# A change to a kernel

A Trainium2 kernel in raw Bass. Each change is traced through the code before it is run; then its result is given, and at the end why.

## The inputs

The reference program's inputs, by name, type and shape:

~~~text
x: float32 [8, 128, 256]
ctx_512: float32 [8, 128, 64]
g_xattn: float32 [2]
g_ffn: float32 [2]
L0_ffn_w_gate_up: float32 [1408, 256]
L0_ffn_w_down: float32 [256, 704]
L1_xattn_Wq: float32 [2048, 256]
L1_xattn_w_kc_q: float32 [16, 128, 192]
L1_xattn_w_kc_kv: float32 [16, 128, 64]
L1_xattn_W_qr: float32 [16, 192, 64]
L1_xattn_W_kr: float32 [16, 64, 64]
L1_xattn_Wo: float32 [256, 2048]
L1_ffn_w_up_q: int32 [1024, 256]
L1_ffn_w_up_scale: float32 [1024, 4]
L1_ffn_b_up: float32 [1024]
L1_ffn_w_up_lora_a: float32 [256, 16]
L1_ffn_w_up_lora_b: float32 [16, 1024]
L1_ffn_w_down_q: int32 [256, 1024]
L1_ffn_w_down_scale: float32 [256, 16]
L1_ffn_b_down: float32 [256]
L1_ffn_w_down_lora_a: float32 [1024, 16]
L1_ffn_w_down_lora_b: float32 [16, 256]
~~~

## The kernel

This version passes the check below. Parts that the changes do not touch are left out, as marked.

~~~python
from contextlib import ExitStack
import concourse.bass as bass
import numpy as np
from concourse import mybir
ACT = mybir.ActivationFunctionType
ALU = mybir.AluOpType
X = mybir.AxisListType.X
F32 = mybir.dt.float32
BF16 = mybir.dt.bfloat16
I32 = mybir.dt.int32
P = 128
NB, S, D = 8, 128, 256
DC = D // P
CTX = 64
LN_EPS = 1e-5
HD, KV, G = 8, 8, 4
KP = KV // 2
# ... lines 18 to 22 left out
FI = 704
FO = 2 * FI
OC = FO // P
IC = (FI + P - 1) // P
ILAST = FI - (IC - 1) * P
QMAX = 127.0
MAGIC = 1.5 * 2.0 ** 23
QEPS = 1e-8
H1, DCQ, R = 16, 192, 64
HP = H1 // 2
QT = 4
PT2 = HP // QT
CW = 3 * P
FH = 1024
HC = FH // P
LR = 16
BLK = 64
def stacked_ffn_attention_kernel(nc, x, ctx_kv, g_xattn, g_ffn, w1, w2, wq, kcq, kckv, wqr_t, wkr_t, wo_t,
                                 upq_t, ups_t, b_up, up_a_t, up_b, dnq_t, dns_t, b_dn, dn_a_t, dn_b,
                                 ident_in, cosq, sinq, cosk, sink, out):
    with ExitStack() as stack:
        def sb(name, shape, dt=F32):
            return stack.enter_context(nc.sbuf_tensor(name, shape, dt))
        def psum(name):
            return stack.enter_context(nc.psum_tensor(name, [P, 1024], F32))
        def sem(name):
            return stack.enter_context(nc.semaphore(name))
        PA = [psum("PA0"), psum("PA1")]
        PB = [psum("PB0"), psum("PB1")]
        PAb = [t[:, :].bitcast(BF16) for t in PA]
        PBb = [t[:, :].bitcast(BF16) for t in PB]
        ident = sb("ident", [P, P])
        ident_b = sb("ident_b", [P, P], BF16)
        onesf = sb("onesf", [P, P])
        ones_b = sb("ones_b", [P, P], BF16)
        neghalf = sb("neghalf", [P, 1])
        gx = sb("gx", [P, 2])
        gf = sb("gf", [P, 2])
        tx = sb("tx", [P, 2])
        tf = sb("tf", [P, 2])
        ck = sb("ck", [P, CTX])
        sk = sb("sk", [P, CTX])
        W1T = sb("W1T", [P, DC, FO], BF16)
        w1s_b = sb("w1s_b", [P, FO])
        W2T = sb("W2T", [P, IC, D], BF16)
        w2s_b = sb("w2s_b", [P, D])
        WC = sb("WC", [P, DC, HP * CW])
        M = sb("M", [P, 2, HP, 4, 64])
        N2 = sb("N2", [P, HP, D])
        WU = sb("WU", [P, DC, FH])
        WD = sb("WD", [P, HC, D])
        b3 = sb("b3", [P, FH + D], BF16)
# ... lines 75 to 79 left out
        area1 = take(9216)
# ... lines 81 to 87 left out
        w1_in = area1[:, 0:2816].rearrange("p (c d) -> p c d", c=OC)
        w1q = area1[:, 2816:4224].bitcast(BF16).rearrange("p (c d) -> p c d", c=OC)
        w2_in = area1[:, 4224:5632].rearrange("p (c d) -> p c d", c=2)
        w2q = area1[:, 5632:6336].bitcast(BF16).rearrange("p (c d) -> p c d", c=2)
        diag = area1[:, 6336:8000].rearrange("p (c d) -> p c d", c=OC + 2)
# ... lines 93 to 98 stand in the diff
        fold = [take(4096), take(4096)]
        late = [0]
        def share():
# ... lines 102 to 108 stand in the diff
        xT3 = rest[:, 1024:1408].rearrange("p (c s) -> p c s", s=P)
        xT4 = rest[:, 1408:1664].rearrange("p (c s) -> p c s", s=P)
        hqT = rest[:, 1664:2048].bitcast(BF16).rearrange("p (c s) -> p c s", s=P)
        xqT = rest[:, 2048:2176].bitcast(BF16).rearrange("p (c s) -> p c s", s=P)
        hq = rest[:, 2176:2528].bitcast(BF16)
        xq = rest[:, 2528:2656].bitcast(BF16)
# ... lines 115 to 120 stand in the diff
        ld_b = small[64:64 + LR, FH:FH + D]
        x0 = sb("x0", [P, D])
        xr = sb("xr", [P, D])
        ctx0 = sb("ctx0", [P, CTX])
        xh1 = sb("xh1", [P, HQ, HD])
# ... lines 126 to 145 left out
        nm1 = sb("nm1", [P, 8, H1], BF16)
        mT1 = sb("mT1", [3 * H1, P], BF16)
        rs1 = sb("rs1", [P, H1])
        w1c = sb("w1c", [P, 3, OC])
        w2c = sb("w2c", [P, 3, 2])
        st = [sb(f"st{n}", [P, 7]) for n in range(4)]
        mv = [sb(f"mv{n}", [P, 2]) for n in range(4)]
# ... lines 153 to 159 stand in the diff
        pool_setup, dve_setup, gates_ready = sem("pool_setup"), sem("dve_setup"), sem("gates_ready")
# ... lines 161 to 167 stand in the diff
        k_part, sk_ready, v_ready = many("k_part", 4), sem("sk_ready"), sem("v_ready")
        qT_full, kT_full, qst_ready, kst_ready = sem("qT_full"), sem("kT_full"), sem("qst_ready"), sem("kst_ready")
        s0_full, max0_done = many("s0_full", KP), many("max0_done", KP)
        nm0_ready, mT0_full, mT0_ready = sem("nm0_ready"), sem("mT0_full"), sem("mT0_ready")
        s0T_full, exp0_done = many("s0T_full", KP), many("exp0_done", KP)
        pv0_full, ot_ready, oT_full = sem("pv0_full"), sem("ot_ready"), sem("oT_full")
        x1_ready = sem("x1_ready")
        xq_ready = sem("xq_ready")
        xqT_full, xqT_ready, gate_full, up_full = sem("xqT_full"), sem("xqT_ready"), sem("gate_full"), sem("up_full")
        gs_ready, us_ready, th_ready = sem("gs_ready"), sem("us_ready"), sem("th_ready")
        hq_ready = sem("hq_ready")
        hqT_full, hqT_ready, dn0_full = sem("hqT_full"), sem("hqT_ready"), sem("dn0_full")
# ... lines 180 to 189 left out
        up1_full, h2T_ready, y_full, y_ready = many("up1_full", 2), many("h2T_ready", 2), sem("y_full"), sem("y_ready")
# ... lines 191 to 210 left out
        def heads_in(hg):
            a = fold[hg // 2][:, (hg % 2) * 1792:(hg % 2 + 1) * 1792]
# ... lines 213 to 219 stand in the diff
        def pairs(tile):
            return tile[:, 0:PT2 * CW].rearrange("p (a c) -> p a c", a=PT2)
# ... lines 222 to 266 stand in the diff
                for u in used:
                    wait(sp, u, value(sp, n))
                sp.dma_start(dst[:], batch(dram, n)).then_inc(s, 16)
            def maxima0(n):
                wait(sp, mT0_ready, value(sp, n + 1))
                for e in range(2):
                    sp.dma_start(Qst[64 * e + KROWS:64 * e + MROWS, :, :], mT0[48 * e:48 * e + 48, :]).then_inc(l_mrow0, 16)
# ... lines 274 to 285 stand in the diff
            def step(i, a, f, q):
                load(xr, x, i, l_xr, x1_ready)
                load(ctx1, ctx_kv, i, l_ctx1, kr_ready)
                if q:
                    load(x0, x, i + 2, l_x0, sq_ready)
                if a:
                    maxima0(i + 1)
                if q:
                    load(ctx0, ctx_kv, i + 2, l_ctx0, v_ready, sk_ready)
                maxima1(i)
            schedule_q(sp, before, step, lambda: None)
        @block.gpsimd
        def _(pool):
            nc.gpsimd.memset(ones_b[:], 1.0).then_inc(pool_setup, 1)
            nc.gpsimd.memset(onesf[:], 1.0).then_inc(pool_setup, 1)
            nc.gpsimd.memset(neghalf[:], -0.5).then_inc(pool_setup, 1)
            nc.gpsimd.memset(Sq[:, :, KROWS:64], 0.0).then_inc(pool_setup, 1)
            nc.gpsimd.memset(Sk[:, :, MROWS:64], 0.0).then_inc(pool_setup, 1)
            nc.gpsimd.memset(Sk[:, :, KROWS:MROWS], 1.0).then_inc(pool_setup, 1)
# ... lines 305 to 313 stand in the diff
            slots = Sk[:, :, 0:KROWS].rearrange("p k (a b d) -> p k a b d", a=2, b=3)
            cv = ctx0[:].rearrange("p (k d) -> p k d", d=HD)
            twice = [P, KV, 2, HD]
            one = onesf[:, 0:KV * HD].rearrange("p (k d) -> p k d", d=HD)
            one2 = onesf[:].rearrange("p (k b d) -> p k b d", b=2, d=HD)
            def keys0(n):
                t, v = value(pool, n), value(pool, n + 1)
                wait(pool, l_ctx0, value(pool, 16 * n + 16))
                wait(pool, kT_full, t)
                nc.gpsimd.tensor_tensor(slots[:, :, :, 0, :], cv.unsqueeze(2).broadcast_to(twice), one2, ALU.mult).then_inc(k_part[0], 1)
                nc.gpsimd.tensor_tensor(slots[:, :, 1, 2, :], cv, one, ALU.mult)
                wait(pool, k_part[0], v)
                nc.gpsimd.tensor_tensor(rk1[:], cv, slots[:, :, 0, 0, :], ALU.subtract).then_inc(k_part[1], 1)
                wait(pool, k_part[1], v)
                nc.gpsimd.tensor_tensor(slots[:, :, :, 1, :], rk1[:].unsqueeze(2).broadcast_to(twice), one2, ALU.mult).then_inc(k_part[2], 1)
                wait(pool, k_part[2], v)
                nc.gpsimd.tensor_tensor(rk2[:], rk1[:], slots[:, :, 0, 1, :], ALU.subtract).then_inc(k_part[3], 1)
                wait(pool, k_part[3], v)
                nc.gpsimd.tensor_tensor(slots[:, :, 0, 2, :], rk2[:], one, ALU.mult).then_inc(sk_ready, 1)
            def values0(n):
                wait(pool, pv0_full, value(pool, n))
                nc.gpsimd.tensor_tensor(Vaug[:, :, 0:HD], cv, one, ALU.mult).then_inc(v_ready, 1)
            def keys1(n):
                v = value(pool, n + 1)
                wait(pool, l_ctx1, value(pool, 16 * n + 16))
                nc.gpsimd.tensor_tensor(kt1[:], ctx1[:], ck[:], ALU.mult).then_inc(kr_part[0], 1)
                nc.gpsimd.tensor_tensor(kt2[:, 0:32], ctx1[:, 32:64], sk[:, 0:32], ALU.mult)
                nc.gpsimd.tensor_tensor(kt2[:, 32:64], ctx1[:, 0:32], sk[:, 32:64], ALU.mult).then_inc(kr_part[1], 1)
                wait(pool, kr_part[0], v)
                wait(pool, kr_part[1], v)
                wait(pool, pv1_full[1], value(pool, n))
# ... lines 345 to 355 stand in the diff
                keys1(i)
                if f:
                    power(3, u)
                power(2, v)
                if q:
                    power(0, x)
                    keys0(i + 2)
                    values0(i + 2)
# ... lines 364 to 391 stand in the diff
                nc.scalar.copy(dst[:, :, 0, :], src[:, :, 0, :])
# ... lines 393 to 400 stand in the diff
            def queries0(v):
                wait(act, qT_full, v)
                nc.scalar.copy(Qst, PAb[0][:, 0:2048].rearrange("p (b s) -> p b s", s=P)).then_inc(qst_ready, 1)
            def maxima0(v):
                wait(act, mT0_full, v)
                nc.scalar.copy(mT0[:], PAb[0][0:3 * HQ, 0:P]).then_inc(mT0_ready, 1)
            def exp0(v, kp):
                wait(act, s0T_full[kp], v)
                nc.scalar.activation(PT[:, kp, :], PA[(kp + 1) % 2][:], ACT.Exp, scale=SC0).then_inc(exp0_done[kp], 1)
# ... lines 410 to 418 left out
            def hidden0(v):
                wait(act, hqT_full, v)
                nc.scalar.copy(hqT[:, 0:IC - 1, :], PBb[0][:, 1024:1024 + (IC - 1) * P].rearrange("p (c s) -> p c s", s=P))
                nc.scalar.copy(hqT[0:ILAST, IC - 1, :], PBb[0][0:ILAST, 1024 + (IC - 1) * P:1024 + IC * P]).then_inc(hqT_ready, 1)
# ... lines 423 to 438 left out
            def ffn_tokens1(v):
                wait(act, xT4_full, v)
                nc.scalar.copy(xT4, PB[0][:, 512:512 + DC * P].rearrange("p (c s) -> p c s", s=P)).then_inc(xT4_ready, 1)
            def relu1(v, half):
                wait(act, up1_full[half], v)
                nc.scalar.activation(h2T[:, 4 * half:4 * half + 4, :],
                                     PB[1][:, 512 * half:512 * half + 512].rearrange("p (c s) -> p c s", s=P),
                                     ACT.Relu).then_inc(h2T_ready[half], 1)
            def batch(dram, n):
                return (dram[n] if isinstance(n, int) else dram[bass.ds(n, 1)].rearrange("b s d -> (b s) d"))
            def store(n):
# ... lines 450 to 463 stand in the diff
                tokens0(v)
                if f:
                    contexts1(u)
                tanh0(v)
                if a:
                    keys0(w)
                hidden0(v)
                if a:
                    queries0(w)
                if f:
                    ffn_tokens1(u)
                    relu1(u, 0)
                tokens1(v)
                if f:
                    relu1(u, 1)
                queries1(v, 0)
                queries1(v, 1)
                queries1(v, 2)
                if a:
                    maxima0(w)
                queries1(v, 3)
                if a:
                    for kp in range(KP):
                        exp0(w, kp)
                maxima1(v)
                if f:
                    store(i - 1)
# ... lines 491 to 498 left out
            schedule(act, before, step, after)
            act.wait_ge(stored, 16 * (NB + 1))
# ... lines 501 to 541 stand in the diff
                nc.vector.tensor_copy(dst[:, :, 0, :], src[:, :, 0, :])
# ... lines 543 to 566 stand in the diff
                wait(dve, dve_link, linked[0] + linked[1])
            def normalise(n, v, src, parts):
                y0, ve, a, b, y1 = rv[n][:, 1:2], rv[n][:, 0:1], rv[n][:, 2:3], rv[n][:, 3:4], rv[n][:, 4:5]
                link(nc.vector.bn_stats(st[n][:, 0:6], src))
                nc.vector.memset(st[n][:, 6:7], 0.0)
                link(nc.vector.bn_aggr(mv[n][:], st[n][:, 0:6]))
                nc.vector.tensor_scalar(ve, mv[n][:, 1:2], LN_EPS, None, ALU.add).then_inc(ln_ve[n], 1)
# ... lines 574 to 606 left out
            def maxima0(v):
                for kp in range(KP):
                    wait(dve, max0_done[kp], v)
                mx, r1, r2 = (t[:].rearrange("p (e h) -> p e h", e=2) for t in (mx0, mr1, mr2))
                minus_parts(mx, lambda c: nm0[:, :, c, :], r1, r2, nm0_ready)
# ... lines 612 to 631 left out
            def hidden0(v):
                wait(dve, gate_full, v)
                nc.vector.scalar_tensor_tensor(gs, PA[0][:, 0:FI], qx[:, 1:2], w1s_b[:, 0:FI], ALU.mult, ALU.mult).then_inc(gs_ready, 1)
                wait(dve, up_full, v)
                nc.vector.scalar_tensor_tensor(us, PA[1][:, 0:FI], qx[:, 3:4], w1s_b[:, FI:FO], ALU.mult, ALU.mult).then_inc(us_ready, 1)
                wait(dve, gs_ready, v)
                wait(dve, us_ready, v)
                link(nc.vector.tensor_tensor(gu, gs, us, ALU.mult))
                wait(dve, th_ready, v)
                link(nc.vector.scalar_tensor_tensor(hm, th, 1.0, gu, ALU.add, ALU.mult))
                scale_of(hm, qh)
                link(nc.vector.tensor_scalar(us, hm, qh[:, 2:3], MAGIC, ALU.mult, ALU.add))
                nc.vector.tensor_scalar(hq, us, MAGIC, None, ALU.subtract).then_inc(hq_ready, 1)
# ... lines 645 to 669 left out
            def contexts1(v, e):
# ... lines 671 to 673 left out
                nc.vector.tensor_tensor(cx.rearrange("p (a e) c -> p a e c", e=2)[:, :, e, :], o[:, :, 0:CTX],
                                        rs1[:, e * HP:(e + 1) * HP].unsqueeze(2).broadcast_to([P, HP, CTX]),
                                        ALU.mult).then_inc(cx_ready[e], 1)
            def residual2(v):
                wait(dve, y_ready, v)
                wait(dve, o1_full, v)
                nc.vector.scalar_tensor_tensor(x3, PB[1][:, 0:D], tx[:, 1:2], x2, ALU.mult, ALU.add).then_inc(x3_ready, 1)
# ... lines 681 to 683 left out
            def result(v):
                wait(dve, y_full, v)
                wait(dve, stored, value(dve, 16 * v))
# ... lines 687 to 696 stand in the diff
            def step(i, a, f, q):
# ... lines 698 to 700 left out
                    linked[0] = value(dve, first + (i - 1) * LINKS)
# ... lines 702 to 707 stand in the diff
                hidden0(v)
# ... lines 709 to 740 left out
            schedule_q(dve, before, step, after)
        @block.tensor
# ... lines 743 to 769 stand in the diff
                    if hg:
                        pe.wait_ge(fold_taken[c], hg)
# ... lines 772 to 779 stand in the diff
                    for a in range(4):
                        p = pg * 4 + a
                        q0 = p * CW
                        o = PB[cs][:, a * 256:(a + 1) * 256]
                        k0, k1 = wkrT[r, 2 * p * R:(2 * p + 1) * R], wkrT[r, (2 * p + 1) * R:(2 * p + 2) * R]
                        mm(o[:, 0:64], wqrT[r, q0:q0 + P], k0)
                        mm(o[0:64, 64:128], wqrT[r, q0 + P:q0 + 192], k0)
# ... lines 787 to 814 stand in the diff
                wait(pe, sk_ready, v)
                for b in range(KP):
                    ins = nc.tensor.transpose(PAb[1][:, 1024 + b * P:1024 + (b + 1) * P], Sk[:, 2 * b:2 * b + 2, :].rearrange("p h c -> p (h c)"),
                                              ident_b[:])
                ins.then_inc(kT_full, 1)
                wait(pe, sq_ready, v)
# ... lines 821 to 837 left out
            def maxima0(v):
                wait(pe, nm0_ready, v)
                nc.tensor.transpose(PAb[0][0:3 * HQ, 0:P], nm0[:].rearrange("p e c h -> p (e c h)"), ident_b[:]).then_inc(mT0_full, 1)
# ... lines 841 to 850 left out
            def values0(v):
                wait(pe, v_ready, v)
                wait(pe, exp0_done[2], v)
                wait(pe, exp0_done[3], v)
                for k in range(KV):
                    j = 32 * (k % 4)
                    ins = mm(PA[1][j:j + 32, (k // 4) * 512:(k // 4 + 1) * 512], Vaug[:, k, :], PT[:, k // 2, (k % 2) * 512:(k % 2 + 1) * 512])
                ins.then_inc(pv0_full, 1)
# ... lines 859 to 868 left out
            def gate_up0(v):
                wait(pe, xqT_ready, v)
                for half, full in ((0, gate_full), (1, up_full)):
                    for a, b in ((0, 512), (512, FI)):
# ... lines 873 to 880 stand in the diff
                ins.then_inc(hqT_full, 1)
            def down0(v):
                wait(pe, hqT_ready, v)
                for c in range(IC):
# ... lines 885 to 963 left out
            def up1(v, half):
# ... lines 965 to 971 left out
                ins.then_inc(up1_full[half], 1)
            def down1(v, half, after_scores):
# ... lines 974 to 979 left out
                for k in range(4 * half, 4 * half + 4):
                    mm(y, h2T[:, k, :], WD[:, k, :], k == 0, False)
# ... lines 982 to 999 stand in the diff
                    values1(u, 1)
# ... lines 1001 to 1004 left out
                if a:
# ... lines 1006 to 1012 stand in the diff
                if f:
# ... lines 1014 to 1065 left out
def rope_constants():
    sin, cos = rope_table(S, DCQ)
    half = DCQ // 2
# ... lines 1069 to 1075 left out
def kernel(x, ctx_512, g_xattn, g_ffn, L0_ffn_w_gate_up, L0_ffn_w_down, L1_xattn_Wq, L1_xattn_w_kc_q, L1_xattn_w_kc_kv,
# ... lines 1077 to 1083 left out
    half = DCQ // 2
    wqr_swapped = np.concatenate([wqr[:, half:], wqr[:, :half]], axis=1)
    cosq, sinq, cosk, sink = rope_constants()
# ... lines 1087 to 1106 left out
~~~

## The check

Each version is built for the chip and then run in the instruction-level simulator with its race detector on. The run must end, and the outputs must be finite and agree with the reference within bounds. A version can fail by a data race, a semaphore race, a deadlock, NaN or inf, wrong values, a read of memory that it has not written, or a refusal by the build. The simulator fills memory that was never written with NaN and refuses most reads of bytes that still belong to an earlier tile. The race detector takes semaphore waits and drains, with what follows from them, as order. Queue order serves between TensorE's matmuls and transposes, except in the row-tile case below; on another engine it does not order a compute instruction's write after an earlier compute instruction's read, whatever the distance. It also counts as data races, when nothing orders them, two engines on one PSUM bank and 32-partition quadrant, reads included; two matmuls from different row tiles of one tiling mode into one bank and quadrant; and two Pool instructions in which different Q7 cores both read or both write the same 16 partitions, the cores being counted from each operand's start partition. A wait on an engine's compute instruction covers its earlier compute instructions. Most reads of SBUF or PSUM bytes last written under another tensor's name are refused, padding included.

## Change 1, to the kernel above

~~~diff
--- before.py
+++ after.py
@@ -93,6 +93,7 @@
         area0 = take(7168)
         PT = area0[:, 0:4096].rearrange("p (k c) -> p k c", k=KP)
         OT = area0[:, 4096:5120].rearrange("p (k c) -> p k c", k=2)
+        rq1, rq2 = (area0[:, 4096 + i * D:4096 + (i + 1) * D].rearrange("p (h d) -> p h d", d=HD) for i in range(2))
         Sq = area0[:, 5120:6144].bitcast(BF16).rearrange("p (h c) -> p h c", h=HQ)
         Qst = area0[:, 6144:7168].bitcast(BF16).rearrange("p (b s) -> p b s", b=KP * G)
         gs, us, th, gu, hm = (area0[:, i * FI:(i + 1) * FI] for i in range(5))
@@ -102,7 +103,6 @@
             late[0] += D
             return fold[0][:, late[0] - D:late[0]]
         at0, x1, xh2, xqm, dn0, x2, xh3, x3, xh4, yo = (share() for _ in range(10))
-        rq1, rq2 = (share().rearrange("p (h d) -> p h d", d=HD) for _ in range(2))
         cq, sq = fold[0][:, 3072:3072 + CW], fold[0][:, 3072 + CW:3072 + 2 * CW]
         rest = fold[1]
         Mrow = rest[:, 0:1024].bitcast(BF16).rearrange("p (h s) -> p h s", h=H1)
@@ -115,6 +115,7 @@
         small = take(1920)
         b_in = small[0:3, 0:FH + D]
         bs = small[0:3, FH + D:].bitcast(BF16)
+        b_part = sb("b_part", [3, FH + D], BF16)
         lu_a = small[32:32 + LR, 0:D]
         lu_b = small[32:32 + LR, D:D + FH]
         ld_a = small[64:64 + LR, 0:FH]
@@ -153,7 +154,7 @@
         rv = [sb(f"rv{n}", [P, 5]) for n in range(4)]
         def many(name, n):
             return [sem(f"{name}{i}") for i in range(n)]
-        l_const, l_w1, l_w2, l_small = sem("l_const"), sem("l_w1"), sem("l_w2"), sem("l_small")
+        l_ident, l_const, l_w1, l_w2, l_small = sem("l_ident"), sem("l_const"), sem("l_w1"), sem("l_w2"), sem("l_small")
         l_heads, l_rope, l_out, l_up, l_dn = many("l_heads", 4), sem("l_rope"), many("l_out", 2), sem("l_up"), sem("l_dn")
         l_x0, l_xr, l_tables, l_ctx0, l_ctx1, l_mrow0, l_mrow1, stored = (sem("l_x0"), sem("l_xr"), sem("l_tables"), sem("l_ctx0"), sem("l_ctx1"), sem("l_mrow0"),
                                                           sem("l_mrow1"), sem("stored"))
@@ -161,7 +162,7 @@
         w1q_ready, w2q_ready, diag_ready = sem("w1q_ready"), sem("w2q_ready"), sem("diag_ready")
         ffn0_full, ffn0_taken = sem("ffn0_full"), sem("ffn0_taken")
         fold_full, fold_taken, fold_lora = many("fold_full", 2), many("fold_taken", 2), sem("fold_lora")
-        lora_added = sem("lora_added")
+        lora_added, bias_link = sem("lora_added"), sem("bias_link")
         ln_ve, ln_pow = many("ln_ve", 4), many("ln_pow", 4)
         dve_link = sem("dve_link")
         sq_ready = sem("sq_ready")
@@ -213,7 +214,7 @@
             return (a[:, 0:1024].rearrange("p (h d) -> p h d", h=4), a[:, 1024:1792].rearrange("p (h q) -> p h q", h=4))
         wqrT, wkrT = fold[0][:, 0:HP * CW], fold[0][:, HP * CW:HP * CW + H1 * R]
         def out_in(c):
-            a = fold[1 - c]
+            a = area1[:, 4096 + c * 2560:4096 + (c + 1) * 2560]
             return (a[:, 0:2048].rearrange("p (h d) -> p h d", h=8), a[:, 2048:2560].rearrange("p (h d) -> p h d", h=8))
         upq, ups = fold[1][:, 0:2048].bitcast(I32), fold[1][:, 2048:4096]
         dnq, dns = fold[0][:, 0:2048].bitcast(I32), fold[0][:, 2048:4096]
@@ -222,45 +223,6 @@
         block = stack.enter_context(nc.Block())
         @block.sync
         def _(sp):
-            for dst, src in ((ident, ident_in), (ck, cosk), (sk, sink)):
-                sp.dma_start(dst[:], src).then_inc(l_const, 16)
-            for dst, src in ((gx, g_xattn), (gf, g_ffn)):
-                sp.dma_start(dst[:], src.partition_broadcast(P)).then_inc(l_const, 16)
-            sp.dma_start(w1_in, w1.rearrange("(c p) d -> p c d", p=P)).then_inc(l_w1, 16)
-            sp.dma_start(w2_in, w2.rearrange("(c p) d -> p c d", p=P)).then_inc(l_w2, 16)
-            for hg in range(4):
-                a, b = heads_in(hg)
-                sp.dma_start(a, wq[hg * 512:(hg + 1) * 512, :].rearrange("(h k) d -> k h d", k=P)).then_inc(l_heads[hg], 16)
-                sp.dma_start(b, kcq[hg * 4:(hg + 1) * 4].rearrange("h k q -> k h q")).then_inc(l_heads[hg], 16)
-            for dst, src in ((lu_a, up_a_t), (lu_b, up_b), (ld_a, dn_a_t), (ld_b, dn_b)):
-                sp.dma_start(dst, src).then_inc(l_small, 16)
-            sp.dma_start(b_in[:, 0:FH], b_up.partition_broadcast(3)).then_inc(l_small, 16)
-            sp.dma_start(b_in[:, FH:FH + D], b_dn.partition_broadcast(3)).then_inc(l_small, 16)
-            sp.wait_ge(fold_full[0], 2)
-            sp.wait_ge(fold_full[1], 2)
-            sp.dma_start(wqrT, wqr_t).then_inc(l_rope, 16)
-            sp.dma_start(wkrT[0:64, :], wkr_t).then_inc(l_rope, 16)
-            sp.dma_start(wkrT[64:128, :], wkr_t).then_inc(l_rope, 16)
-            def load_out(c):
-                a, b = out_in(c)
-                sp.dma_start(a, wo_t[:, c * 8:(c + 1) * 8, :]).then_inc(l_out[c], 16)
-                sp.dma_start(b, kckv[c * 8:(c + 1) * 8].rearrange("h k q -> k h q")).then_inc(l_out[c], 16)
-            sp.wait_ge(fold_full[0], 4)
-            sp.wait_ge(fold_full[1], 4)
-            load_out(0)
-            sp.wait_ge(fold_full[0], 6)
-            sp.wait_ge(fold_full[1], 6)
-            load_out(1)
-            sp.wait_ge(fold_full[0], 7)
-            sp.dma_start(upq.rearrange("p (c h) -> p c h", c=DC), upq_t.rearrange("(c p) h -> p c h", p=P)).then_inc(l_up, 16)
-            for blk in range(D // BLK):
-                sp.dma_start(ups[(blk % 2) * BLK:(blk % 2 + 1) * BLK, (blk // 2) * FH:(blk // 2 + 1) * FH],
-                             ups_t[blk].partition_broadcast(BLK)).then_inc(l_up, 16)
-            sp.wait_ge(fold_full[1], 7)
-            sp.dma_start(dnq.rearrange("p (c d) -> p c d", c=HC), dnq_t.rearrange("(c p) d -> p c d", p=P)).then_inc(l_dn, 16)
-            for b in range(2):
-                sp.dma_start(dns[b * BLK:(b + 1) * BLK, :].rearrange("p (c d) -> p c d", c=HC),
-                             dns_t.rearrange("(c b) d -> b c d", b=2)[b].partition_broadcast(BLK)).then_inc(l_dn, 16)
             def batch(dram, n):
                 return (dram[n] if isinstance(n, int) else dram[bass.ds(n, 1)].rearrange("b s d -> (b s) d"))
             def load(dst, dram, n, s, *used):
@@ -274,12 +236,53 @@
             def maxima1(n):
                 wait(sp, mT1_ready, value(sp, n + 1))
                 sp.dma_start(Mrow[0:3, :, :], mT1[:]).then_inc(l_mrow1, 16)
+            def load_heads(hg):
+                a, b = heads_in(hg)
+                sp.dma_start(a, wq[hg * 512:(hg + 1) * 512, :].rearrange("(h k) d -> k h d", k=P)).then_inc(l_heads[hg], 16)
+                sp.dma_start(b, kcq[hg * 4:(hg + 1) * 4].rearrange("h k q -> k h q")).then_inc(l_heads[hg], 16)
+            def folded(n):
+                sp.wait_ge(fold_full[0], n)
+                sp.wait_ge(fold_full[1], n)
             def before():
                 load(x0, x, 0, l_x0)
                 load(ctx0, ctx_kv, 0, l_ctx0)
+                sp.dma_start(ident[:], ident_in).then_inc(l_ident, 16)
+                load_heads(0)
+                sp.dma_start(w1_in, w1.rearrange("(c p) d -> p c d", p=P)).then_inc(l_w1, 16)
+                load_heads(1)
+                for dst, src in ((ck, cosk), (sk, sink)):
+                    sp.dma_start(dst[:], src).then_inc(l_const, 16)
+                for dst, src in ((gx, g_xattn), (gf, g_ffn)):
+                    sp.dma_start(dst[:], src.partition_broadcast(P)).then_inc(l_const, 16)
+                load_heads(2)
                 load(x0, x, 1, l_x0, sq_ready)
+                load_heads(3)
+                sp.dma_start(w2_in, w2.rearrange("(c p) d -> p c d", p=P)).then_inc(l_w2, 16)
+                folded(2)
+                sp.dma_start(wqrT, wqr_t).then_inc(l_rope, 16)
+                sp.dma_start(wkrT[0:64, :], wkr_t).then_inc(l_rope, 16)
+                sp.dma_start(wkrT[64:128, :], wkr_t).then_inc(l_rope, 16)
+                maxima0(0)
                 load(ctx0, ctx_kv, 1, l_ctx0, v_ready, sk_ready)
-                maxima0(0)
+                for dst, src in ((lu_a, up_a_t), (lu_b, up_b), (ld_a, dn_a_t), (ld_b, dn_b)):
+                    sp.dma_start(dst, src).then_inc(l_small, 16)
+                sp.dma_start(b_in[:, 0:FH], b_up.partition_broadcast(3)).then_inc(l_small, 16)
+                sp.dma_start(b_in[:, FH:FH + D], b_dn.partition_broadcast(3)).then_inc(l_small, 16)
+                folded(4)
+                sp.dma_start(upq.rearrange("p (c h) -> p c h", c=DC), upq_t.rearrange("(c p) h -> p c h", p=P)).then_inc(l_up, 16)
+                for blk in range(D // BLK):
+                    sp.dma_start(ups[(blk % 2) * BLK:(blk % 2 + 1) * BLK, (blk // 2) * FH:(blk // 2 + 1) * FH],
+                                 ups_t[blk].partition_broadcast(BLK)).then_inc(l_up, 16)
+                folded(6)
+                sp.dma_start(dnq.rearrange("p (c d) -> p c d", c=HC), dnq_t.rearrange("(c p) d -> p c d", p=P)).then_inc(l_dn, 16)
+                for b in range(2):
+                    sp.dma_start(dns[b * BLK:(b + 1) * BLK, :].rearrange("p (c d) -> p c d", c=HC),
+                                 dns_t.rearrange("(c b) d -> b c d", b=2)[b].partition_broadcast(BLK)).then_inc(l_dn, 16)
+                sp.wait_ge(ffn0_full, 6)
+                for c in range(2):
+                    a, b = out_in(c)
+                    sp.dma_start(a, wo_t[:, c * 8:(c + 1) * 8, :]).then_inc(l_out[c], 16)
+                    sp.dma_start(b, kckv[c * 8:(c + 1) * 8].rearrange("h k q -> k h q")).then_inc(l_out[c], 16)
                 sp.wait_ge(lora_added, 4)
                 sp.dma_start(cq, cosq).then_inc(l_tables, 16)
                 sp.dma_start(sq, sinq).then_inc(l_tables, 16)
@@ -305,9 +308,6 @@
             nc.gpsimd.memset(Vaug[:, :, HD:HD + 1], 1.0).then_inc(pool_setup, 1)
             nc.gpsimd.memset(Vaug[:, :, HD + 1:32], 0.0).then_inc(pool_setup, 1)
             nc.gpsimd.memset(KR[:, 2 * CTX:2 * CTX + 1], 1.0).then_inc(pool_setup, 1)
-            nc.gpsimd.memset(b3[:], 0.0).then_inc(pool_setup, 1)
-            nc.gpsimd.memset(M[:], 0.0).then_inc(pool_setup, 1)
-            pool.wait_ge(l_const, 16 * 5)
             def power(n, v):
                 wait(pool, ln_ve[n], v)
                 nc.gpsimd.tensor_tensor(rv[n][:, 1:2], rv[n][:, 0:1], neghalf[:], ALU.pow).then_inc(ln_pow[n], 1)
@@ -345,11 +345,36 @@
                 nc.gpsimd.tensor_tensor(KR[:, 0:2 * CTX].rearrange("p (a c) -> p a c", a=2),
                                         kt1[:].unsqueeze(1).broadcast_to([P, 2, CTX]),
                                         kt2[:].unsqueeze(1).broadcast_to([P, 2, CTX]), ALU.add).then_inc(kr_ready, 1)
+            def biases():
+                n = FH + D
+                row, ones3 = b3[0:3, :], onesf[0:3, 0:1].broadcast_to([3, n])
+                def one_row(r):
+                    return ident[0:3, r:r + 1].broadcast_to([3, n])
+                steps = [0]
+                def link(ins):
+                    steps[0] += 1
+                    ins.then_inc(bias_link, 1)
+                    pool.wait_ge(bias_link, steps[0])
+                pool.wait_ge(l_small, 16 * 6)
+                link(nc.gpsimd.tensor_tensor(bs, b_in, ones3, ALU.mult))
+                link(nc.gpsimd.tensor_tensor(row, bs, one_row(0), ALU.mult))
+                for r in (1, 2):
+                    link(nc.gpsimd.tensor_tensor(b_in, b_in, bs, ALU.subtract))
+                    link(nc.gpsimd.tensor_tensor(bs, b_in, ones3, ALU.mult))
+                    link(nc.gpsimd.tensor_tensor(b_part[:], bs, one_row(r), ALU.mult))
+                    link(nc.gpsimd.tensor_tensor(row, row, b_part[:], ALU.add))
             def before():
-                for n in range(2):
-                    power(0, n + 1)
-                    keys0(n)
-                    values0(n)
+                power(0, 1)
+                keys0(0)
+                values0(0)
+                nc.gpsimd.memset(b3[:], 0.0).then_inc(pool_setup, 1)
+                nc.gpsimd.memset(M[:], 0.0).then_inc(pool_setup, 1)
+                pool.wait_ge(l_ident, 16)
+                pool.wait_ge(l_const, 16 * 4)
+                power(0, 2)
+                keys0(1)
+                biases()
+                values0(1)
             def step(i, a, f, q):
                 u, v, x = value(pool, i), value(pool, i + 1), value(pool, i + 3)
                 power(1, v)
@@ -364,28 +389,37 @@
             schedule_q(pool, before, step, lambda: power(3, NB))
         @block.scalar
         def _(act):
-            act.wait_ge(l_const, 16 * 5)
-            nc.scalar.activation(tx[:], gx[:], ACT.Tanh).then_inc(gates_ready, 1)
-            nc.scalar.activation(tf[:], gf[:], ACT.Tanh).then_inc(gates_ready, 1)
-            act.wait_ge(gates_ready, 2)
-            for c in range(DC):
-                act.wait_ge(ffn0_full, 1 + c)
-                nc.scalar.copy(W1T[:, c, :], PAb[c][:, 0:FO]).then_inc(ffn0_taken, 1)
-            act.wait_ge(ffn0_full, 3)
-            nc.scalar.copy(W2T[:, 0:IC - 1, :], PAb[0][:, 0:(IC - 1) * D].rearrange("p (c d) -> p c d", d=D))
-            nc.scalar.copy(W2T[0:ILAST, IC - 1, :], PAb[0][0:ILAST, (IC - 1) * D:IC * D]).then_inc(ffn0_taken, 1)
-            act.wait_ge(ffn0_full, 4)
-            nc.scalar.copy(w1s_b[:, 0:1024], PA[1][:]).then_inc(ffn0_taken, 1)
-            act.wait_ge(ffn0_full, 5)
-            nc.scalar.copy(w1s_b[:, 1024:FO], PA[0][:, 0:FO - 1024]).then_inc(ffn0_taken, 1)
-            act.wait_ge(ffn0_full, 6)
-            nc.scalar.activation(w2s_b[:], PA[1][:, 0:D], ACT.Copy, scale=tf[:, 0:1]).then_inc(ffn0_taken, 1)
-            for hg in range(4):
-                act.wait_ge(fold_full[0], hg + 1)
-                nc.scalar.copy(WC[:, 0, hg * 768:(hg + 1) * 768].rearrange("p (h q) -> p h q", h=4),
-                               PB[0][:].rearrange("p (h q) -> p h q", h=4)[:, :, 0:DCQ]).then_inc(fold_taken[0], 1)
-            act.wait_ge(pool_setup, 11)
-            for pg in range(2):
+            def gates():
+                act.wait_ge(l_const, 16 * 4)
+                nc.scalar.activation(tx[:], gx[:], ACT.Tanh).then_inc(gates_ready, 1)
+                nc.scalar.activation(tf[:], gf[:], ACT.Tanh).then_inc(gates_ready, 1)
+                act.wait_ge(gates_ready, 2)
+            def fold_heads(hg):
+                for c in range(DC):
+                    act.wait_ge(fold_full[c], hg + 1)
+                    nc.scalar.copy(WC[:, c, hg * 768:(hg + 1) * 768].rearrange("p (h q) -> p h q", h=4),
+                                   PB[c][:].rearrange("p (h q) -> p h q", h=4)[:, :, 0:DCQ]).then_inc(fold_taken[c], 1)
+            def scales0():
+                act.wait_ge(w1q_ready, 1)
+                act.wait_ge(w2q_ready, 1)
+                for k in range(OC + 2):
+                    sc = w1c[:, 1, k:k + 1] if k < OC else w2c[:, 1, k - OC:k - OC + 1]
+                    nc.scalar.activation(diag[:, k, :], ident[:], ACT.Copy, scale=sc).then_inc(diag_ready, 1)
+            def weights0():
+                for c in range(DC):
+                    act.wait_ge(ffn0_full, 1 + c)
+                    nc.scalar.copy(W1T[:, c, :], PAb[c][:, 0:FO]).then_inc(ffn0_taken, 1)
+                act.wait_ge(ffn0_full, 3)
+                nc.scalar.copy(W2T[:, 0:IC - 1, :], PAb[0][:, 0:(IC - 1) * D].rearrange("p (c d) -> p c d", d=D))
+                nc.scalar.copy(W2T[0:ILAST, IC - 1, :], PAb[0][0:ILAST, (IC - 1) * D:IC * D]).then_inc(ffn0_taken, 1)
+                act.wait_ge(ffn0_full, 4)
+                nc.scalar.copy(w1s_b[:, 0:1024], PA[1][:]).then_inc(ffn0_taken, 1)
+                act.wait_ge(ffn0_full, 5)
+                nc.scalar.copy(w1s_b[:, 1024:FO], PA[0][:, 0:FO - 1024]).then_inc(ffn0_taken, 1)
+                act.wait_ge(ffn0_full, 6)
+                nc.scalar.activation(w2s_b[:], PA[1][:, 0:D], ACT.Copy, scale=tf[:, 0:1]).then_inc(ffn0_taken, 1)
+            def fold_rope(pg):
+                act.wait_ge(pool_setup, 11)
                 act.wait_ge(fold_full[0], 5 + pg)
                 src = PB[0][:].rearrange("p (a k c) -> p a k c", a=4, k=4)
                 dst = M[:, 0, pg * 4:(pg + 1) * 4, :, :]
@@ -393,8 +427,9 @@
                 nc.scalar.copy(dst[:, :, 3, :], src[:, :, 3, :])
                 nc.scalar.copy(dst[0:64, :, 1, :], src[0:64, :, 1, :])
                 nc.scalar.copy(dst[64:128, :, 2, :], src[64:128, :, 2, :]).then_inc(fold_taken[0], 1)
-            act.wait_ge(fold_full[0], 7)
-            nc.scalar.copy(N2[:, 0:4, :], PB[0][:].rearrange("p (a d) -> p a d", a=4)).then_inc(fold_taken[0], 1)
+            def fold_out():
+                act.wait_ge(fold_full[0], 7)
+                nc.scalar.copy(N2[:, 0:4, :], PB[0][:].rearrange("p (a d) -> p a d", a=4)).then_inc(fold_taken[0], 1)
             def keys0(v):
                 wait(act, kT_full, v)
                 nc.scalar.copy(Kst[:], PAb[1][:, 1024:1024 + KP * P].rearrange("p (b s) -> p b s", s=P)).then_inc(kst_ready, 1)
@@ -450,14 +485,26 @@
                 wait(act, y_ready, value(act, n + 2))
                 act.dma_start(batch(out, n), yo).then_inc(stored, 16)
             def before():
+                fold_heads(0)
                 keys0(1)
                 queries0(1)
+                fold_heads(1)
+                fold_heads(2)
                 maxima0(1)
+                fold_heads(3)
                 for kp in range(KP):
                     exp0(1, kp)
+                gates()
+                fold_rope(0)
+                scales0()
+                weights0()
+                fold_rope(1)
+                act.wait_ge(sq_ready, 2)
             def step(i, a, f):
                 u, v, w = value(act, i), value(act, i + 1), value(act, i + 2)
                 outputs0(v)
+                if not f:
+                    fold_out()
                 if f:
                     exp1(u, 0)
                     exp1(u, 1)
@@ -501,41 +548,21 @@
         @block.vector
         def _(dve):
             setup = [0]
-            def step(ins):
+            def step_of_setup(ins):
                 setup[0] += 1
                 ins.then_inc(dve_setup, 1)
                 dve.wait_ge(dve_setup, setup[0])
+            def row_scales(w_in, c):
+                step_of_setup(nc.vector.tensor_reduce(c[:, 0, :], w_in, X, ALU.max, apply_absolute_value=True))
+                step_of_setup(nc.vector.tensor_scalar(c[:, 1, :], c[:, 0, :], 1.0 / QMAX, QEPS, ALU.mult, ALU.max))
+                step_of_setup(nc.vector.reciprocal(c[:, 2, :], c[:, 1, :]))
             def quantise(w_in, wq_out, c, n, ready):
-                step(nc.vector.tensor_reduce(c[:, 0, :], w_in, X, ALU.max, apply_absolute_value=True))
-                step(nc.vector.tensor_scalar(c[:, 1, :], c[:, 0, :], 1.0 / QMAX, QEPS, ALU.mult, ALU.max))
-                step(nc.vector.reciprocal(c[:, 2, :], c[:, 1, :]))
                 for k in range(n):
                     ins = nc.vector.tensor_scalar(w_in[:, k, :], w_in[:, k, :], c[:, 2, k:k + 1], MAGIC, ALU.mult, ALU.add)
-                step(ins)
+                step_of_setup(ins)
                 nc.vector.tensor_scalar(wq_out, w_in, MAGIC, None, ALU.subtract).then_inc(ready, 1)
-            dve.wait_ge(l_const, 16 * 5)
-            step(nc.vector.tensor_copy(ident_b[:], ident[:]))
-            dve.wait_ge(l_w1, 16)
-            quantise(w1_in, w1q, w1c, OC, w1q_ready)
-            dve.wait_ge(l_w2, 16)
-            quantise(w2_in, w2q, w2c, 2, w2q_ready)
-            for k in range(OC + 2):
-                sc = w1c[:, 1, k:k + 1] if k < OC else w2c[:, 1, k - OC:k - OC + 1]
-                nc.vector.tensor_scalar(diag[:, k, :], ident[:], sc, None, ALU.mult).then_inc(diag_ready, 1)
-            for hg in range(4):
-                dve.wait_ge(fold_full[1], hg + 1)
-                nc.vector.tensor_copy(WC[:, 1, hg * 768:(hg + 1) * 768].rearrange("p (h q) -> p h q", h=4),
-                                      PB[1][:].rearrange("p (h q) -> p h q", h=4)[:, :, 0:DCQ]).then_inc(fold_taken[1], 1)
-            dve.wait_ge(pool_setup, 11)
-            dve.wait_ge(l_small, 16 * 6)
-            row = b3[0:3, :]
-            step(nc.vector.tensor_copy(bs, b_in))
-            step(nc.vector.tensor_scalar(row, bs, ident[0:3, 0:1], None, ALU.mult))
-            for r in (1, 2):
-                step(nc.vector.tensor_tensor(b_in, b_in, bs, ALU.subtract))
-                step(nc.vector.tensor_copy(bs, b_in))
-                step(nc.vector.scalar_tensor_tensor(row, bs, ident[0:3, r:r + 1], row, ALU.mult, ALU.add))
-            for pg in range(2):
+            def fold_rope(pg):
+                dve.wait_ge(pool_setup, 11)
                 dve.wait_ge(fold_full[1], 5 + pg)
                 src = PB[1][:].rearrange("p (a k c) -> p a k c", a=4, k=4)
                 dst = M[:, 1, pg * 4:(pg + 1) * 4, :, :]
@@ -543,24 +570,28 @@
                 nc.vector.tensor_copy(dst[:, :, 3, :], src[:, :, 3, :])
                 nc.vector.tensor_copy(dst[0:64, :, 1, :], src[0:64, :, 1, :])
                 nc.vector.tensor_copy(dst[64:128, :, 2, :], src[64:128, :, 2, :]).then_inc(fold_taken[1], 1)
-            dve.wait_ge(fold_full[1], 7)
-            nc.vector.tensor_copy(N2[:, 4:8, :], PB[1][:].rearrange("p (a d) -> p a d", a=4)).then_inc(fold_taken[1], 1)
-            dve.wait_ge(l_up, 16 * 5)
-            step(nc.vector.scalar_tensor_tensor(WU[:].rearrange("p c h -> p (c h)"), upq, -7.5, ups, ALU.add, ALU.mult))
-            for c in range(DC):
-                dve.wait_ge(fold_lora, 1 + c)
-                nc.vector.tensor_tensor(WU[:, c, :], WU[:, c, :], PB[c][:], ALU.add).then_inc(lora_added, 1)
-            dve.wait_ge(l_dn, 16 * 3)
-            step(nc.vector.scalar_tensor_tensor(WD[:].rearrange("p c d -> p (c d)"), dnq, -7.5, dns, ALU.add, ALU.mult))
-            for c in range(2):
-                dve.wait_ge(fold_lora, 3 + c)
-                half = WD[:, 4 * c:4 * c + 4, :].rearrange("p c d -> p (c d)")
-                nc.vector.tensor_tensor(half, half, PB[c][:], ALU.add).then_inc(lora_added, 1)
-            step(nc.vector.memset(Mrow, 0.0))
-            nc.vector.memset(yo[:, 0:1], 0.0).then_inc(stored, 16)
-            nc.vector.memset(yo[:, 1:2], 0.0).then_inc(y_ready, 1)
-            step(nc.vector.memset(nm1[:, 3:8, :], 0.0))
-            dve.wait_ge(gates_ready, 2)
+            def fold_out():
+                dve.wait_ge(fold_full[1], 7)
+                nc.vector.tensor_copy(N2[:, 4:8, :], PB[1][:].rearrange("p (a d) -> p a d", a=4)).then_inc(fold_taken[1], 1)
+            def fold_up():
+                dve.wait_ge(l_up, 16 * 5)
+                step_of_setup(nc.vector.scalar_tensor_tensor(WU[:].rearrange("p c h -> p (c h)"), upq, -7.5, ups, ALU.add, ALU.mult))
+                for c in range(DC):
+                    dve.wait_ge(fold_lora, 1 + c)
+                    nc.vector.tensor_tensor(WU[:, c, :], WU[:, c, :], PB[c][:], ALU.add).then_inc(lora_added, 1)
+            def fold_down():
+                dve.wait_ge(l_dn, 16 * 3)
+                step_of_setup(nc.vector.scalar_tensor_tensor(WD[:].rearrange("p c d -> p (c d)"), dnq, -7.5, dns, ALU.add, ALU.mult))
+                for c in range(2):
+                    dve.wait_ge(fold_lora, 3 + c)
+                    half = WD[:, 4 * c:4 * c + 4, :].rearrange("p c d -> p (c d)")
+                    nc.vector.tensor_tensor(half, half, PB[c][:], ALU.add).then_inc(lora_added, 1)
+            def clear():
+                step_of_setup(nc.vector.memset(Mrow, 0.0))
+                step_of_setup(nc.vector.memset(nm1[:, 3:8, :], 0.0))
+                nc.vector.memset(yo[:, 0:1], 0.0).then_inc(stored, 16)
+                nc.vector.memset(yo[:, 1:2], 0.0).then_inc(y_ready, 1)
+                dve.wait_ge(gates_ready, 2)
             def link(ins):
                 linked[1] += 1
                 ins.then_inc(dve_link, 1)
@@ -687,10 +718,23 @@
                 nc.vector.scalar_tensor_tensor(yo, PB[1][:, 512:512 + D], tf[:, 1:2], x3, ALU.mult, ALU.add).then_inc(y_ready, 1)
             def before():
                 queries0(1)
+                dve.wait_ge(l_ident, 16)
+                step_of_setup(nc.vector.tensor_copy(ident_b[:], ident[:]))
+                dve.wait_ge(l_w1, 16)
+                row_scales(w1_in, w1c)
                 for kp in range(KP):
                     maximum0(1, kp)
                 maxima0(1)
+                quantise(w1_in, w1q, w1c, OC, w1q_ready)
+                dve.wait_ge(l_w2, 16)
+                row_scales(w2_in, w2c)
+                quantise(w2_in, w2q, w2c, 2, w2q_ready)
+                fold_rope(0)
                 queries0(2)
+                fold_rope(1)
+                fold_up()
+                fold_down()
+                clear()
                 dve.wait_ge(l_tables, 32)
                 linked[0], linked[1] = linked[1], 0
             LINKS = 49
@@ -702,6 +746,8 @@
                 u, v, w, x = value(dve, i), value(dve, i + 1), value(dve, i + 2), value(dve, i + 3)
                 residual0(v)
                 tokens0(v)
+                if not f:
+                    fold_out()
                 if f:
                     contexts1(u, 0)
                     contexts1(u, 1)
@@ -743,27 +789,7 @@
         def _(pe):
             def mm(out_, lhsT, rhs, start=True, stop=True):
                 return nc.tensor.matmul(out_, lhsT, rhs, start=start, stop=stop, skip_group_check=True)
-            pe.wait_ge(w1q_ready, 1)
-            for c in range(DC):
-                for k in range(OC):
-                    ins = nc.tensor.transpose(PAb[c][:, k * P:(k + 1) * P], w1q[:, k, c * P:(c + 1) * P], ident_b[:])
-                ins.then_inc(ffn0_full, 1)
-            pe.wait_ge(w2q_ready, 1)
-            pe.wait_ge(ffn0_taken, 1)
-            for c in range(IC):
-                w = P if c < IC - 1 else ILAST
-                for oc in range(2):
-                    ins = nc.tensor.transpose(PAb[0][0:w, c * D + oc * P:c * D + (oc + 1) * P],
-                                              w2q[:, oc, c * P:c * P + w], ident_b[:])
-            ins.then_inc(ffn0_full, 1)
-            pe.wait_ge(pool_setup, 11)
-            pe.wait_ge(diag_ready, OC + 2)
-            for n, (k0, k1) in enumerate(((0, 8), (8, OC), (OC, OC + 2))):
-                pe.wait_ge(ffn0_taken, 2 + n)
-                for k in range(k0, k1):
-                    ins = mm(PA[(n + 1) % 2][:, (k - k0) * P:(k - k0 + 1) * P], onesf[:], diag[:, k, :])
-                ins.then_inc(ffn0_full, 1)
-            for hg in range(4):
+            def fold_heads(hg):
                 pe.wait_ge(l_heads[hg], 32)
                 a, b = heads_in(hg)
                 for c in range(DC):
@@ -772,8 +798,30 @@
                     for h in range(4):
                         ins = mm(PB[c][:, h * 256:h * 256 + DCQ], a[:, h, c * P:(c + 1) * P], b[:, h, :])
                     ins.then_inc(fold_full[c], 1)
-            pe.wait_ge(l_rope, 48)
-            for pg in range(2):
+            def weights0_up():
+                pe.wait_ge(w1q_ready, 1)
+                for c in range(DC):
+                    pe.wait_ge(exp0_done[3 - c], 1)
+                    for k in range(OC):
+                        ins = nc.tensor.transpose(PAb[c][:, k * P:(k + 1) * P], w1q[:, k, c * P:(c + 1) * P], ident_b[:])
+                    ins.then_inc(ffn0_full, 1)
+            def weights0_down():
+                pe.wait_ge(w2q_ready, 1)
+                pe.wait_ge(ffn0_taken, 1)
+                for c in range(IC):
+                    w = P if c < IC - 1 else ILAST
+                    for oc in range(2):
+                        ins = nc.tensor.transpose(PAb[0][0:w, c * D + oc * P:c * D + (oc + 1) * P],
+                                                  w2q[:, oc, c * P:c * P + w], ident_b[:])
+                ins.then_inc(ffn0_full, 1)
+                pe.wait_ge(diag_ready, OC + 2)
+                for n, (k0, k1) in enumerate(((0, 8), (8, OC), (OC, OC + 2))):
+                    pe.wait_ge(ffn0_taken, 2 + n)
+                    for k in range(k0, k1):
+                        ins = mm(PA[(n + 1) % 2][:, (k - k0) * P:(k - k0 + 1) * P], onesf[:], diag[:, k, :])
+                    ins.then_inc(ffn0_full, 1)
+            def fold_rope(pg):
+                pe.wait_ge(l_rope, 48)
                 for cs in range(2):
                     pe.wait_ge(fold_taken[cs], 4 + pg)
                     r = slice(64 * cs, 64 * cs + 64)
@@ -787,28 +835,26 @@
                         mm(o[64:128, 128:192], wqrT[r, q0 + 192:q0 + 256], k1)
                         ins = mm(o[:, 192:256], wqrT[r, q0 + 256:q0 + CW], k1)
                     ins.then_inc(fold_full[cs], 1)
-            for c in range(2):
+            def fold_out(c):
                 pe.wait_ge(l_out[c], 32)
-                pe.wait_ge(fold_taken[c], 6)
                 a, b = out_in(c)
                 for h in range(8):
                     e = 64 * (h % 2)
                     ins = mm(PB[c][e:e + 64, (h // 2) * D:(h // 2 + 1) * D], b[:, h, :], a[:, h, :])
                 ins.then_inc(fold_full[c], 1)
-            pe.wait_ge(l_small, 16 * 6)
-            for c in range(DC):
-                pe.wait_ge(fold_taken[c], 7)
-                for h in range(2):
-                    ins = mm(PB[c][:, h * 512:(h + 1) * 512], lu_a[:, c * P:(c + 1) * P], lu_b[:, h * 512:(h + 1) * 512])
-                ins.then_inc(fold_lora, 1)
-            for c in range(2):
-                pe.wait_ge(lora_added, 1 + c)
-                for h in range(4):
-                    k = c * 4 + h
-                    ins = mm(PB[c][:, h * D:(h + 1) * D], ld_a[:, k * P:(k + 1) * P], ld_b[:])
-                ins.then_inc(fold_lora, 1)
-            pe.wait_ge(lora_added, 4)
-            pe.wait_ge(ffn0_taken, 6)
+            def fold_ffn():
+                pe.wait_ge(l_small, 16 * 6)
+                for c in range(DC):
+                    pe.wait_ge(fold_taken[c], 6)
+                    for h in range(2):
+                        ins = mm(PB[c][:, h * 512:(h + 1) * 512], lu_a[:, c * P:(c + 1) * P], lu_b[:, h * 512:(h + 1) * 512])
+                    ins.then_inc(fold_lora, 1)
+                for c in range(2):
+                    pe.wait_ge(lora_added, 1 + c)
+                    for h in range(4):
+                        k = c * 4 + h
+                        ins = mm(PB[c][:, h * D:(h + 1) * D], ld_a[:, k * P:(k + 1) * P], ld_b[:])
+                    ins.then_inc(fold_lora, 1)
             def stacks0(v):
                 t = value(pe, v - 1)
                 wait(pe, us_ready, t)
@@ -873,8 +919,10 @@
                         for c in range(DC):
                             ins = mm(PA[half][:, a:b], xqT[:, c, :], W1T[:, c, half * FI + a:half * FI + b], c == 0, c == DC - 1)
                     ins.then_inc(full, 1)
-            def hidden0(v):
+            def hidden0(v, f):
                 wait(pe, hq_ready, v)
+                if not f:
+                    pe.wait_ge(fold_taken[0], 7)
                 for c in range(IC):
                     w = P if c < IC - 1 else ILAST
                     ins = nc.tensor.transpose(PBb[0][0:w, 1024 + c * P:1024 + (c + 1) * P], hq[:, c * P:c * P + w], ident_b[:])
@@ -982,18 +1030,37 @@
                 if half == 1:
                     mm(y, ones_b[:], b3[:, FH:FH + D], False, True).then_inc(y_full, 1)
             def before():
+                pe.wait_ge(pool_setup, 9)
+                fold_heads(0)
+                pe.wait_ge(l_ident, 16)
+                pe.wait_ge(dve_setup, 1)
                 stacks0(1)
+                fold_heads(1)
                 for kp in range(KP):
                     scores0(1, kp)
+                fold_heads(2)
                 maxima0(1)
+                fold_heads(3)
                 for kp in range(KP):
                     scores0T(1, kp)
+                fold_rope(0)
+                weights0_up()
+                fold_rope(1)
+                weights0_down()
+                fold_ffn()
+                pe.wait_ge(ffn0_taken, 6)
+                pe.wait_ge(lora_added, 4)
+                pe.wait_ge(bias_link, 10)
             def step(i, a, f):
                 u, v, w = value(pe, i), value(pe, i + 1), value(pe, i + 2)
                 values0(v)
+                if not f:
+                    fold_out(0)
                 if f:
                     scores1T(u, 0)
                 outputs0(v)
+                if not f:
+                    fold_out(1)
                 if f:
                     scores1T(u, 1)
                     values1(u, 0)
@@ -1006,7 +1073,7 @@
                     stacks0(w)
                 if f:
                     outputs1(u)
-                hidden0(v)
+                hidden0(v, f)
                 down0(v)
                 if a:
                     scores0(w, 0)
~~~

### Trace

1. Hunks in order.
- `rq1, rq2` move from `fold[0]` shares to `area0[:, 4096:4608]`, over the start of `OT`.
- New tensor `b_part`, [3, 1280] bf16. New semaphores `l_ident` and `bias_link`.
- `out_in` moves to `area1[:, 4096:9216]`.
- SP: all loads go into `before`, interleaved with batch 0.
- Pool: the `b3` and `M` memsets come later, and `biases()` is new.
- ACT: takes both halves of the head folding and the diag writes; `fold_out` goes to step 0.
- DVE: setup is split into functions and interleaved.
- PE: likewise, with `fold_out` in step 0 and a `fold_taken[0]` wait in `hidden0`.

2. `rq1`/`rq2` against `OT`. `queries0(1)` and `queries0(2)` use columns 4096 to 4607 before step 0. Can the first `OT` write meet those reads? `act.wait_ge(sq_ready, 2)` stands before the first `outputs0`, and PE also waits `lora_added` 4, which DVE gives after `queries0(2)`, before `values0` raises `pv0_full`. In a steady trip `residual0(v)` precedes later DVE work, so `OT` has been consumed. The place of `queries0` in the DVE step and the body of ACT `outputs0` are left out, so the reverse order in the loop cannot be checked.

3. `out_in`. The new bytes cover the end of `w1q` (2816 to 4224), `w2_in`, `w2q` and `diag` (to 8000). SP waits `ffn0_full` 6, the last diag matmul. PE had earlier waited `w1q_ready`, `w2q_ready` and `diag_ready`, and its transposes precede that matmul. All older users are covered. Together the two pieces end at 4096+5120 = 9216, the size of `area1`. Lines 81 to 87 could alias the tail; nothing printed shows it.

4. The `fold` regions. Heads 0 and 1 lie in `fold[0]`; `folded(2)` precedes `wqrT`/`wkrT` there (3072+1024 = 4096 columns). Heads 2 and 3 lie in `fold[1]`; `folded(4)` precedes `upq`. `folded(6)` precedes `dnq` in `fold[0]`, after both rope groups. `cq` and `sq` wait `lora_added` 4, after the linked read of `dnq` and `dns`. `Mrow` and `yo` are cleared after `fold_up` and `fold_down`, whose dequantising reads end in `step_of_setup`. Each reuse has its wait.

5. Pool counts. Before `before()` there are 9 memsets: ones_b, onesf, neghalf, Sq, Sk, Sk, Vaug, Vaug, KR. PE's `pool_setup` 9 matches. `b3` and `M` make 11, as `fold_rope` on ACT and DVE requires. The increments come from one in-order engine, so no other producer can meet 9.

6. Pool reading its own memsets. The old DVE waited `pool_setup` 11 before `queries0`, so `ln_ve` carried that back to Pool. DVE now starts with `queries0(1)`, with no printed wait. Can `power(0, 1)` read `neghalf`, or `keys0(0)` read `onesf`, too early? Six memsets lie between `neghalf` and the read, operands start at partition 0, and the Trainium skill says each Q7 core is strict FIFO and serves its own 16 partitions. The same core writes and reads each row. The check denies queue order to a write after a read; this is a read after a write at a distance. Probably ordered, but it is the thinnest new access.

7. `biases()`. The links are 1+1+2·4 = 10; PE waits `bias_link` 10. `small[0:3, 1280:1920]` is 640 fp32, viewed as 1280 bf16, which fits. The first pass sets row 0; r = 1 and 2 add masked residues, so each row receives one nonzero part and the bf16 add is exact. All operands are SBUF at partition 0, legal for Pool. `row` follows the `b3` memset through the `k_part` waits of `keys0(1)`. `ident` follows `l_ident`. `b_part` is written by the link before it is read.

8. Start-up trace for deadlock.
- SP: x0, ctx0, ident, heads 0, w1, heads 1 and 2, then `sq_ready` 1, which DVE gives first in its queue.
- PE: heads 0, `stacks0(1)` (needs `sk_ready`, `sq_ready`), heads 1, scores, heads 2, maxima, heads 3.
- ACT: heads 0, keys, queries, heads 1 and 2, maxima, heads 3. Each `fold_taken` needed is given earlier in this order.
- DVE: `row_scales` needs only w1, then the maxima. SP `maxima0(0)` follows `folded(2)`, already met by heads 1.

9. Later start-up. DVE `fold_rope(0)` needs `fold_full[1]` 5 and 11 memsets; Pool gives the latter before its `power(0, 2)`. DVE `queries0(2)` then feeds that power. PE `fold_rope(1)` needs `fold_taken` 5 from both engines; ACT then does `scales0`, DVE having finished `quantise`. PE `weights0_down` alternates with ACT `weights0`. `fold_ffn` needs `fold_taken` 6 of both; ACT `fold_rope(1)` gives that of `fold_taken[0]` after `weights0`, and DVE `fold_rope(1)` that of `fold_taken[1]`, neither needing `fold_ffn`. `biases` precedes `values0(1)`, which alone needs step 0's `pv0_full`. No cycle appears.

10. PSUM in start-up. `weights0_up` writes PA0 after `exp0_done[3]` and PA1 after `exp0_done[2]`: `PA[(kp+1) % 2]` makes kp 3 use PA0 and kp 2 use PA1. That fits. `values0` in PA1 comes after `ffn0_taken` 6. The bank of `scores0` is left out.

11. `fold_out` in step 0. Its PB0 and PB1 are free: PE waited `lora_added` 4. `fold_full` reaches 7; ACT and DVE read, raising `fold_taken` to 7. PE `hidden0` writes PB0 after `fold_taken[0]` 7. PB1 is covered by `hq_ready`, since DVE `fold_out` precedes its `hidden0`. Both also order `N2` before step 1's reads. Could `outputs0` or the xq transposes use PB sooner? Those lines are left out.

12. Removed waits. `l_const` becomes 4 for ck, sk, gx, gf. `ident` reaches ACT `scales0` through `w1q_ready`, which follows DVE's `l_ident` wait. PE waits `l_ident` and `dve_setup` 1 before using `ident_b`. `gates_ready` 2 stays in `clear()`. `WC` reaches PE through `fold_taken` 4 and `M` through 6. `linked` is still reset after `queries0(2)`.

13. Space. `b_part` costs 2560 bytes per partition; the total cannot be formed from the printed lines.

14. Weighing. No printed line gives a certain fault. The riskiest new access is the `rq1`/`rq2` alias over `OT`, closed at the start by `act.wait_ge(sq_ready, 2)`; the Pool constants and hidden PSUM banks remain as lesser doubts, a race being the likeliest failure. The forecast is a pass.

Verdict before the run: it passes the check (chance of passing: 73 in 100).

### Result

The version failed with a data race.

~~~text
RaceCondition: Single-core race (core 0)
READ(neghalf) without proper synchronization with prior op WRITE(neghalf) which is Pool instruction #7, but this READ is only synchronized with Pool instructions through #4.
Prior Instruction I-180 :  PL Memset out=[dt.float32@neghalf_set:[[1, 128], [1, 1]]] mode=Const constant=3204448256  update:S[pool_setup]++1
Current Instruction I-188 :  PL TensorTensor wait:S[ln_ve0]>=1 out=[dt.float32@rv0_set+1:[[5, 128], [1, 1]]] in=[dt.float32@rv0_set:[[5, 128], [1, 1]], dt.float32@neghalf_set:[[1, 128], [1, 1]]] op=AluOpType.pow  update:S[ln_pow0]++1
~~~

## Trying a fix

Step 6 found this access but took queue order as enough. The `power(0, 1)` read, I-188, is ordered only through Pool #4; the `neghalf` write, I-180, is #7. Waiting `pool_setup` 9 before it covers all nine memsets, including `onesf` for `keys0(0)`, the same slip.

~~~diff
--- before.py
+++ after.py
@@ -365,4 +365,5 @@
                     link(nc.gpsimd.tensor_tensor(row, row, b_part[:], ALU.add))
             def before():
+                pool.wait_ge(pool_setup, 9)
                 power(0, 1)
                 keys0(0)
~~~

All nine increments come from memsets queued before the new wait, so it cannot deadlock. It orders the reads of `neghalf` and `onesf` after their writes. The increments from `b3` and `M` follow it, so they stay safe for PE's wait for 9. A second fault may have been hidden: the loop order of `rq1` against `OT`, the left-out aliases of `area1`, or a PSUM bank. Those weigh more than the patch. Chance of passing: 72 in 100.

The patched version passed the check.

The run confirms that `pool.wait_ge(pool_setup, 9)` removes the reported race and that the check finds no other. It does not test the cover for `onesf` separately, and the patched version was not run on a chip. The patch cures the fault and keeps the whole change. It adds one order: `power(0, 1)`, and what follows it on Pool, comes after the nine memsets. The second faults that the forecast feared over left-out lines did not show.

## Why change 1 failed

The deciding rule comes from the check's text: semaphore waits and drains order accesses, and queue order serves between TensorE's matmuls and transposes, except in the row-tile case.

In the kernel before, DVE executed `dve.wait_ge(pool_setup, 11)` ahead of `queries0(1)`, so the `ln_ve` increment carried completion of every Pool memset back to Pool. The change moves that wait into DVE's `fold_rope`, behind `queries0(1)`.

Harm on a chip is unclear. Both accesses start at partition 0, so each Q7 core reads what it wrote itself. The Trainium skill's stale-read warning is about partitions that a different core wrote, so this pair is not its case. What the run shows is that the check finds no order between the two.

The trace in hindsight. Step 6 closed the pair wrongly. It wrote: "The check denies queue order to a write after a read; this is a read after a write at a distance. Probably ordered". The check's clause about a write after a read was taken as permission for the opposite direction. The text before that clause grants order to waits and drains, and queue order between TensorE's matmuls and transposes, except in the row-tile case; nothing grants it to a Pool read over six later memsets. The strict FIFO and same-core argument speaks about the engine, not the detector.

The test available beforehand was to seek a wait on `pool_setup` between the memset and `power(0, 1)`, on Pool or through DVE's `ln_ve`. The printed code of the failing version has none, while the removed DVE lines show the old one.

Step 14 then named the `rq1`/`rq2` alias as the riskiest new access and ranked the Pool constants as lesser doubts; the patched version passed with that alias unchanged. Step 12, listing removed waits, left out DVE's early `pool_setup` wait. The `b_part`, `b3` and count checks of step 7 recount correctly.

To carry over. When setup waits are moved later so that work can start earlier, check whether a removed wait on another engine was what ordered an engine's reads after its own memsets. On Pool, close such a read with a semaphore wait or a drain, there or reached through another engine, not with queue order or the number of instructions between.
